# A change to a kernel

A Trainium2 kernel in raw Bass. Each change is traced through the code before it is run; then its result is given, and at the end why.

## The inputs

From the reference program:

~~~python
kernel_name = 'mk_prb_d1_jaxref_r2_836a6c'
~~~

The reference program's inputs, by name, type and shape:

~~~text
L0_attn_x: float32 [8, 1024, 512]
L0_attn_time_decay: float32 [16, 1]
L0_attn_time_first: float32 [16, 1]
L0_attn_time_mix: float32 [1, 1, 512]
L0_attn_Wk: float32 [512, 512]
L0_attn_Wv: float32 [512, 512]
L0_attn_Wr: float32 [512, 512]
L0_attn_Wo: float32 [512, 512]
L0_ffn_weight: float32 [512, 512]
L0_ffn_ln_gamma: float32 [512]
L0_ffn_ln_beta: float32 [512]
~~~

## The kernel

This version passes the check below. Parts that the changes do not touch are left out, as marked.

~~~python
from contextlib import ExitStack
import math
import concourse.bass as bass
from concourse import mybir
F32 = mybir.dt.float32
F32R = mybir.dt.float32r
ALU = mybir.AluOpType
ACT = mybir.ActivationFunctionType
AX = mybir.AxisListType
P = 128
TILE = 512
LN_EPS = 1e-5
# ... lines 13 to 17 left out
POOL_CHUNKS, ACT_CHUNKS = (0, 1), (2, 3)
ROUND = 1.5 * 2.0 ** 23
SLOT_KINDS = ["ffn_own0", "ffn_other0", "mix_own1", "ffn_own1", "ffn_other1", "mix_next0"]
SLOTS = [(kind, ch) for kind in SLOT_KINDS for ch in range(4)]
SLOT_KINDS_B = ["ffn_other0", "ffn_own0", "mix_own1", "ffn_other1", "ffn_own1", "mix_next0"]
SLOTS_B = [(kind, ch) for kind in SLOT_KINDS_B for ch in range(4)]
# ... lines 24 to 26 left out
RING = 4
# ... lines 28 to 30 left out
def mixed_decay_kernel(nc, x, constants, weights, Wf, out):
    B, T, C = x.shape
    CH = C // P
    Q = TILE // P
    HALF = B // 2
    assert (CH, Q, T // TILE, 2 * HALF) == (4, 4, 2, B)
    CHUNKS = 2 * CH
    GROUPS = 3 * CHUNKS
    x_t = x.rearrange("b (t q p) c -> b t p q c", q=Q, p=P)
    out_t = out.rearrange("b (t q p) c -> b t p q c", q=Q, p=P)
# ... lines 41 to 46 stand in the diff
        def sem(name):
            return ctx.enter_context(nc.semaphore(name))
        names = ["k", "v", "r", "o"]
        WH = {n: sb(f"w{n}_hi", [P, CH, C], F32R) for n in names}
        WL = {n: sb(f"w{n}_lo", [P, CH, C], F32R) for n in names}
        WQ = sb("w_ternary", [P, CH, C], F32R)
        X = [sb(f"x{t}", [P, Q, C]) for t in range(2)]
        XN = sb("normed", [P, Q, C])
        ZA = sb("other", [P, Q, C])
        ZB = sb("parked", [P, Q, C])
        U = sb("evacuated", [P, RING, TILE])
        WS = sb("shifted_part", [P, 2, TILE])
        XH = [sb(f"xm_hi{t}", [P, CH, TILE], F32R) for t in range(2)]
        XL = [sb(f"xm_lo{t}", [P, CH, TILE], F32R) for t in range(2)]
        AH = sb("ffn_hi", [P, CH, TILE], F32R)
        AL = sb("ffn_lo", [P, CH, TILE], F32R)
        KV = sb("k_and_kv", [P, 2, 2, TILE])
        E = sb("gate", [P, 2, TILE])
# ... lines 65 to 70 stand in the diff
        tmx1 = sb("one_minus_mix", [P, CH])
        state = sb("state", [P, CH, 2])
        last_x = sb("last_token", [P, CH])
# ... lines 74 to 79 stand in the diff
        am = sb("absmax", [P, 4 * CH])
        mx = sb("absmax_all", [P, 4 * CH])
        sc = sb("scalars", [P, 8])
        eps_k = sb("k_eps", [P, 1])
        round_c = sb("minus_round", [P, 1])
        one_c = sb("one", [P, 1])
        KVR = ctx.enter_context(nc.psum_tensor("kvr", [P, 3, TILE], F32))
        OUT = ctx.enter_context(nc.psum_tensor("out_banks", [P, Q, C], F32))
        TB = ctx.enter_context(nc.psum_tensor("transposed", [P, TILE], F32))
        s_x = [sem(f"x_loaded{t}") for t in range(2)]
        s_xq = [sem(f"first_x_loaded{q}") for q in range(Q)]
# ... lines 91 to 96 stand in the diff
        s_w = [sem(f"w_loaded_{n}") for n in names + ["f"]]
        s_small = sem("small_loaded")
        pe_g = sem("pe_groups")
        pe_t = sem("pe_slots")
# ... lines 101 to 113 left out
        act_u = sem("act_evacuated")
# ... lines 115 to 117 left out
        dve_w = sem("dve_w_lo")
# ... lines 119 to 126 left out
        dve_x = sem("dve_mixed_or_clipped")
        dve_lo = sem("dve_lo")
        dve_mx = sem("dve_absmax_all")
        dve_bn = sem("dve_bn_stats")
        dve_mv = sem("dve_mean_var")
        dve_out = sem("dve_out_banks_added")
# ... lines 133 to 138 stand in the diff
        pool_za = sem("pool_other_normed")
        pool_sum = sem("pool_weight_sum")
        pool_max = sem("pool_gamma")
        STEPS, MIX_STEPS = 9, 3
        CREDIT = 1
# ... lines 144 to 156 stand in the diff
            if ph == "A":
                return CH + 2 * CH * b + sum(kind.startswith("mix") for kind, _ in SLOTS[:n])
            return CH + 2 * CH * HALF + len(SLOTS) * (b - HALF) + n
        def is_split(ph, n):
            return ph != "A" or SLOTS[n][0].startswith("mix")
        def slot_of(ph, n):
            return ("mix_next0", n) if ph == "P" else (SLOTS_B if ph == "B" else SLOTS)[n]
        def first_slot(kind, ph="A"):
            return (SLOTS_B if ph == "B" else SLOTS).index((kind, 0))
        def normed_count(b, ph, kind):
# ... lines 167 to 176 stand in the diff
            return 4 * HALF + 2 * (b - HALF) + ["own1", "next0"].index(tile) + 1
        def stats_place(ph, tile):
            return stats_number(0 if ph == "A" else HALF, ph, tile) % 2
        def steps_before(i, ph):
            return STEPS * i if ph == "A" else STEPS * 4 * HALF + MIX_STEPS * (i - 4 * HALF)
        def bank_use(b, ph, what):
            before = Q * BANK_USES[ph].index(what)
            if ph == "A":
                return 2 * Q * b + before
            return 2 * Q * HALF + 4 * Q * (b - HALF) + before
        def slot_ahead(g, is_last):
            return None if is_last and SLOTS[g][0] == "mix_next0" else g
# ... lines 189 to 195 left out
        def _(sp):
            def load_weight(n):
                i = names.index(n)
                sp.dma_start(RAW[n], weights[i].rearrange("(i p) c -> p i c", p=P)).then_inc(s_w[i], 16)
            sp.dma_start(cst[:, :], constants).then_inc(s_small, 16)
            for q in range(Q):
                sp.dma_start(X[0][:, q, :], x_t[0, 0][:, q, :]).then_inc(s_xq[q], 16)
            for n in "kvr":
                load_weight(n)
            sp.dma_start(ZA[:, :, :], x_t[HALF, 0]).then_inc(s_oth, 16)
            sp.wait_ge(dve_w, CH)
            load_weight("o")
            sp.wait_ge(dve_w, 2 * CH)
            sp.dma_start(X[1][:, :, :], x_t[0, 1]).then_inc(s_x[1], 16)
            def store_ffn_input(b, n):
# ... lines 211 to 226 stand in the diff
                store_ffn_input(b, 13)
                sp.wait_ge(s_xst[0], 16 * b + 16)
                sp.dma_start(X[0][:, :, :], x_t[b + 1, 0]).then_inc(s_x[0], 16)
                for n in range(14, 19):
                    store_ffn_input(b, n)
                if not is_last:
# ... lines 233 to 241 stand in the diff
                sp.wait_ge(dve_out, BANKS + bank_use(b, "A", "attn1") + Q)
                sp.dma_start(scratch_t[b, 1], X[1][:, :, :]).then_inc(s_xst[1], 16)
                sp.wait_ge(s_xst[1], 16 * b + 16)
                sp.dma_start(X[1][:, :, :], x_t[b + 1, 1]).then_inc(s_x[1], 16)
            def load_ffn_input(b, what, ch):
                bb = b - HALF if "other" in what else b
                i = FFN_TILES.index(what)
                before, last = (b, FFN_TILES[i - 1]) if i else (b - 1, FFN_TILES[-1])
                sp.wait_ge(act_u, slots_before(before, "B", first_slot(f"ffn_{last}", "B") + ch) + 1)
                sp.dma_start(ZA[:, ch, :], ffn_in[bb, int(what[-1]), ch]).then_inc(s_fld[ch], 16)
            def batch_b(b, is_last=False):
                for ch in range(CH):
                    load_ffn_input(b, "own0", ch)
                sp.wait_ge(dve_out, BANKS + bank_use(b, "B", "other0") + Q)
                sp.dma_start(out_t[b - HALF, 0], ZB[:, :, :]).then_inc(s_parkst, 16)
                for ch in range(CH):
# ... lines 258 to 263 stand in the diff
                sp.wait_ge(s_xst[0], 16 * b + 16)
                if not is_last:
                    sp.dma_start(X[0][:, :, :], x_t[b + 1, 0]).then_inc(s_x[0], 16)
                for ch in range(1, CH):
                    load_ffn_input(b, "own1", ch)
                sp.wait_ge(dve_out, BANKS + bank_use(b, "B", "other1") + Q)
                sp.dma_start(out_t[b - HALF, 1], ZB[:, :, :]).then_inc(s_parkst, 16)
# ... lines 271 to 276 stand in the diff
                        sp.dma_start(out_t[b, 1][:, q, :], X[1][:, q, :]).then_inc(s_xst[1], 16)
                else:
                    sp.wait_ge(dve_out, BANKS + bank_use(b, "B", "attn1") + Q)
                    sp.dma_start(out_t[b, 1], X[1][:, :, :]).then_inc(s_xst[1], 16)
                sp.wait_ge(s_parkst, 32 * (b - HALF) + 32)
                if not is_last:
                    sp.dma_start(ZB[:, :, :], scratch_t[b - HALF + 1, 0]).then_inc(s_park, 16)
                sp.wait_ge(s_xst[1], 16 * b + (16 * Q if is_last else 16))
                if not is_last:
                    sp.dma_start(X[1][:, :, :], x_t[b + 1, 1]).then_inc(s_x[1], 16)
# ... lines 287 to 292 stand in the diff
                batch_b(b)
            batch_b(B - 1, is_last=True)
        @block.tensor
        def _(pe):
            pe.sem_inc(pe_g, CREDIT)
            pe.sem_inc(pe_rw, BANKS - 1)
            pe.sem_inc(pe_ah, CH)
            def transpose_slot(b, ph, n, src):
                _, ch = slot_of(ph, n)
                bank = first_banks[n] if ph == "P" else TB[:, :]
                for q in range(Q):
                    last = nc.tensor.transpose(bank[:, q * P:(q + 1) * P], src[:, q, ch * P:(ch + 1) * P],
                                               ident[:, :])
                last.then_inc(pe_t, 1)
            pe.wait_ge(pool_id, 2)
            for normed in (pool_xn, act_xn):
                pe.wait_ge(normed, CREDIT)
            for m in range(CH):
                transpose_slot(0, "P", m, XN)
            pe.wait_ge(dve_w, CH)
# ... lines 313 to 322 stand in the diff
                            pe.wait_ge(normed, 2 * b + int(kind[-1]) + 1)
                    else:
                        for normed in (pool_xn, act_xn):
                            pe.wait_ge(normed, CREDIT + normed_count(b, ph, kind))
                transpose_slot(b, ph, n, ZA if "other" in kind else XN)
            def project(b, ph, g):
# ... lines 329 to 331 left out
                if m:
                    pe.wait_ge(dve_w, (m + 1) * CH)
                pe.wait_ge((act_k, dve_kv, act_r)[m], CREDIT + CHUNKS * b + c)
                for ch in range(CH):
                    if j == 0 and m == 0:
                        slot0 = first_slot("mix_own1") if t == 1 else -CH
                        pe.wait_ge(dve_lo, RING + slots_before(b, ph, slot0 + ch) + 1)
# ... lines 339 to 344 left out
            def attn_out(b, ph, t):
                first_bank = bank_use(b, ph, f"attn{t}")
                pe.wait_ge(dve_w, 4 * CH)
                for j in range(CH):
                    pe.wait_ge(dve_rl, RING + CHUNKS * b + 4 * t + j + 1)
# ... lines 350 to 362 left out
            def ffn_out(b, what):
                own_tile = what.startswith("own")
                first_bank = bank_use(b, "B", f"attn{what[-1]}" if own_tile else what)
                start_slot = first_slot(f"ffn_{what}", "B")
                for ch in range(CH):
                    pe.wait_ge(dve_lo, RING + slots_before(b, "any", start_slot + ch) + 1)
                    for q in range(Q):
# ... lines 370 to 373 left out
                        last = nc.tensor.matmul(OUT[:, q, :], AL[:, ch, q * P:(q + 1) * P], WQ[:, ch, :],
# ... lines 375 to 377 left out
                    if ch < CH - 1 or own_tile:
                        last.then_inc(pe_ah, 1)
# ... lines 380 to 386 stand in the diff
                        project(b, ph, g)
                        slot(b, ph, n)
                    else:
                        if n is not None:
# ... lines 391 to 403 left out
            batch(B - 1, "B", is_last=True)
        @block.scalar
        def _(act):
            nc.scalar.preload_act_table_set("natural_log_exp_and_others")
            act.sem_inc(act_k, CREDIT)
            act.sem_inc(act_r, CREDIT)
            def evacuate(b, ph, n):
                kind, ch = slot_of(ph, n)
# ... lines 412 to 434 stand in the diff
                    return
                act.wait_ge(dve_x, splits_before(b, ph, n) + 1)
                if kind.startswith("mix"):
                    t = int(kind[-1])
                    if kind == "mix_own1":
                        act.wait_ge(pe_g, CREDIT + GROUPS * b)
                    elif ph != "P":
                        act.wait_ge(pe_g, CREDIT + GROUPS * b + GROUPS // 2)
                    dst = XH[t][:, ch, :]
                else:
                    t = kind[-1]
                    if kind.startswith("ffn_own") and ch == CH - 1:
                        act.wait_ge(pe_out, bank_use(b, ph, f"other{t}") + Q)
# ... lines 448 to 451 left out
                    dst = AH[:, ch, :]
                nc.scalar.activation(dst, U[:, n % RING, :], ACT.Copy).then_inc(act_h, 1)
            def normalise(b, ph, kind):
                t = int(kind[-1])
                if "other" in kind:
                    tile, dst, src, stats = f"other{t}", ZA, ZA, oth
                else:
                    tile, dst, src, stats = ("own1" if t else "next0"), XN, X[t], own[:, t]
                ffn = kind.startswith("ffn")
                i = 4 * b if kind == "ffn_own0" else stats_number(b, ph, tile)
                act.wait_ge(pool_step, STEPS + steps_before(i, ph) + (STEPS if ffn else MIX_STEPS))
                for q in ACT_CHUNKS:
                    last = nc.scalar.activation(dst[:, q, :], src[:, q, :], ACT.Identity,
# ... lines 465 to 472 stand in the diff
                    nc.scalar.activation(WH[n][:, ch, :], RAW[n][:, ch, :], ACT.Copy).then_inc(hi_w[n], 1)
            act.wait_ge(s_small, 16)
# ... lines 475 to 477 left out
            nc.scalar.activation(decay[:, :], decay[:, :], ACT.Exp, scale=-1.0).then_inc(act_c, 1)
            act.wait_ge(pool_step, STEPS + MIX_STEPS)
            for q in ACT_CHUNKS:
                last = nc.scalar.activation(XN[:, q, :], X[0][:, q, :], ACT.Identity,
                                            bias=own[:, 0, 1, q:q + 1], scale=own[:, 0, 0, q:q + 1])
# ... lines 483 to 490 left out
            act.wait_ge(dve_w, 3 * CH)
            def exp_k(b, c):
                act.wait_ge(pe_g, CREDIT + GROUPS * b + 3 * c + 1)
                act.wait_ge(dve_rl, CHUNKS * b + c + 1)
                nc.scalar.activation(KV[:, c % 2, 0, :], KVR[:, 0, :], ACT.Exp).then_inc(act_k, 1)
            def exp_r(b, c):
                act.wait_ge(pe_g, CREDIT + GROUPS * b + 3 * c + 3)
                nc.scalar.activation(E[:, c % 2, :], KVR[:, 2, :], ACT.Exp, scale=-1.0).then_inc(act_r, 1)
                act.wait_ge(act_r, CREDIT + CHUNKS * b + c + 1)
                nc.scalar.activation(E[:, c % 2, :], E[:, c % 2, :], ACT.Ln, bias=one_c[:, :]).then_inc(act_le, 1)
            def ln_sums(b, c):
                act.wait_ge(dve_sum, CREDIT + CHUNKS * b + c + 1)
                nc.scalar.activation(KV[:, c % 2, 0, :], KV[:, c % 2, 0, :], ACT.Ln,
                                     bias=eps_k[:, :]).then_inc(act_ls, 1)
            def quotient(b, c):
                act.wait_ge(dve_l, CHUNKS * b + c + 1)
                nc.scalar.activation(E[:, c % 2, :], E[:, c % 2, :], ACT.Exp, scale=-1.0).then_inc(act_y, 1)
            def rwkv_hi(b, ph, c):
# ... lines 509 to 512 left out
                elif t == 1:
                    act.wait_ge(pe_out, bank_use(b, ph, "attn0") + Q)
# ... lines 515 to 518 left out
                nc.scalar.activation(RH[:, j, :], KV[:, c % 2, 1, :], ACT.Copy).then_inc(act_rh, 1)
            def batch(b, ph, is_last=False, last_a=False):
                last = None
                for g in range(GROUPS):
                    c, m = divmod(g, 3)
                    n = slot_ahead(g, is_last)
                    part1_first = ahead_of_part2(n)
                    if part1_first:
                        evacuate(b, ph, n)
                    if last is not None:
                        high_part(b, ph, last)
# ... lines 530 to 538 stand in the diff
                            ln_sums(b, c - 1)
                            if c == CH:
                                quotient(b, c - 1)
                                rwkv_hi(b, ph, c - 1)
                    elif m == 1 and c and c != CH:
                        quotient(b, c - 1)
                    elif m == 2:
# ... lines 546 to 554 left out
                if last is not None:
# ... lines 556 to 558 left out
                if last_a:
                    act.wait_ge(dve_q, 3)
                    for i in range(CH):
                        nc.scalar.activation(WQ[:, i, :], ZB[:, i, :], ACT.Sign,
                                             bias=round_c[:, :]).then_inc(act_q, 1)
                elif ph == "A":
                    normalise(b + 1, ph, "ffn_own0")
# ... lines 566 to 572 stand in the diff
        @block.vector
        def _(dve):
            V = nc.vector
            dve.sem_inc(dve_kv, CREDIT)
            dve.sem_inc(dve_sum, CREDIT)
            dve.sem_inc(dve_rl, RING)
            dve.sem_inc(dve_lo, RING)
            dve.sem_inc(dve_out, BANKS)
# ... lines 581 to 586 stand in the diff
                if not first:
                    dve.wait_ge(pool_step, STEPS + steps_before(i - 1, ph))
                    dve.wait_ge(dve_mv, i)
                for q in range(Q):
                    if first:
                        dve.wait_ge(s_xq[q], 16)
                    last = V.bn_stats(bnst[:, q, :], src[:, q, :])
                last.then_inc(dve_bn, 1)
                dve.wait_ge(dve_bn, i + 1)
                dve.sem_inc(dve_past, 1)
                for q in range(Q):
# ... lines 598 to 600 left out
            V.tensor_scalar(tmx1[:, :], tmx[:, :], -1.0, 1.0, ALU.mult, ALU.add).then_inc(dve_c, 1)
            stats_of(0, X[0], 0, "A", first=True)
            def tile_stats(b, ph, tile, is_last):
                if tile == "next0":
                    if is_last:
                        return
                    dve.wait_ge(s_x[0], 16 * b + 16)
                    src = X[0]
                elif tile == "own1":
                    dve.wait_ge(s_x[1], 16 * b + 16)
                    src = X[1]
                else:
                    dve.wait_ge(s_oth, 32 * b + 16 * (int(tile[-1]) + 1))
                    src = ZA
                stats_of(stats_number(b, ph, tile), src, stats_place(ph, tile), ph)
            def mix_or_clip(b, ph, n):
                kind, ch = slot_of(ph, n)
# ... lines 618 to 624 stand in the diff
                        V.tensor_tensor(U[:, r, 0:1], U[:, r, 0:1], last_x[:, ch:ch + 1], ALU.add)
                    V.tensor_tensor(U[:, r, 1:TILE], U[:, r, 1:TILE], WS[:, w, 0:TILE - 1],
                                    ALU.add).then_inc(dve_x, 1)
                elif ph == "A":
                    if n == 0:
                        dve.wait_ge(dve_mx, b + 1)
                    col = n if n < first_slot("mix_own1") else n - CH
                    V.tensor_reduce(am[:, col:col + 1], U[:, r, :], AX.X, ALU.max,
                                    apply_absolute_value=True).then_inc(dve_lo, 1)
                else:
                    V.tensor_scalar(U[:, r, :], U[:, r, :], sc[:, 4:5], sc[:, 3:4], ALU.min,
                                    ALU.max).then_inc(dve_x, 1)
            def low_part(b, ph, n):
# ... lines 638 to 646 left out
                V.tensor_tensor(lo, U[:, n % RING, :], hi.bitcast(F32), ALU.subtract).then_inc(dve_lo, 1)
            def weight_lo(n, chunks=range(CH)):
                for ch in chunks:
                    dve.wait_ge(hi_w[n], ch + 1)
                    V.tensor_tensor(WL[n][:, ch, :], RAW[n][:, ch, :], WH[n][:, ch, :].bitcast(F32),
                                    ALU.subtract).then_inc(dve_w, 1)
            dve.wait_ge(s_w[0], 16)
            for ch in range(CH):
                V.tensor_copy(WH["k"][:, ch, :], RAW["k"][:, ch, :]).then_inc(hi_w["k"], 1)
# ... lines 656 to 663 left out
            def ternary_sum():
                dve.wait_ge(s_w[4], 16)
                V.tensor_reduce(sc[:, 0:1], ZB[:, :, :], AX.XY, ALU.add,
                                apply_absolute_value=True).then_inc(dve_q, 1)
            def quantise():
                dve.wait_ge(pool_sum, 1)
                V.tensor_scalar(sc[:, 2:3], sc[:, 1:2], 1.0 / (C * C), None, ALU.mult).then_inc(dve_s, 1)
                dve.wait_ge(dve_s, 2)
                V.tensor_scalar(sc[:, 3:4], sc[:, 2:3], FFN_EPS, None, ALU.add).then_inc(dve_s, 1)
                dve.wait_ge(dve_s, 3)
                V.reciprocal(sc[:, 4:5], sc[:, 3:4]).then_inc(dve_q, 1)
                dve.wait_ge(dve_q, 2)
                V.tensor_scalar(ZB[:, :, :], ZB[:, :, :], sc[:, 4:5], ROUND, ALU.mult, ALU.add).then_inc(dve_q, 1)
            dve.wait_ge(act_c, 2)
            def clamp_k(b, c):
                dve.wait_ge(act_k, CREDIT + CHUNKS * b + c + 1)
                V.tensor_scalar(KV[:, c % 2, 0, :], KV[:, c % 2, 0, :], math.exp(K_CLAMP), None,
                                ALU.min).then_inc(dve_min, 1)
            def recurrence(b, c):
                t, j = divmod(c, CH)
                kv = KV[:, c % 2]
                dve.wait_ge(pe_g, CREDIT + GROUPS * b + 3 * c + 2)
                dve.wait_ge(dve_min, CHUNKS * b + c + 1)
                V.tensor_tensor(kv[:, 1, :], kv[:, 0, :], KVR[:, 1, :], ALU.mult).then_inc(dve_kv, 1)
                dve.wait_ge(dve_sum, CREDIT + CHUNKS * b + c)
# ... lines 689 to 693 left out
                for i in range(2):
                    if i == 1:
                        dve.wait_ge(dve_kv, CREDIT + CHUNKS * b + c + 1)
# ... lines 697 to 702 left out
                V.scalar_tensor_tensor(kv, kv, first[:, j:j + 1], S[:, :, 0:TILE], ALU.mult,
                                       ALU.add).then_inc(dve_sum, 1)
            def denominator(b, c):
                dve.wait_ge(act_ls, CHUNKS * b + c + 1)
                V.tensor_tensor(E[:, c % 2, :], E[:, c % 2, :], KV[:, c % 2, 0, :], ALU.add).then_inc(dve_l, 1)
            def rwkv(b, c):
                dve.wait_ge(act_y, CHUNKS * b + c + 1)
                V.tensor_tensor(KV[:, c % 2, 1, :], KV[:, c % 2, 1, :], E[:, c % 2, :], ALU.mult).then_inc(dve_rw, 1)
            def rwkv_lo(b, c):
                dve.wait_ge(act_rh, CHUNKS * b + c + 1)
                V.tensor_tensor(RL[:, c % CH, :], KV[:, c % 2, 1, :], RH[:, c % CH, :].bitcast(F32),
                                ALU.subtract).then_inc(dve_rl, 1)
            def add_out(b, ph, what, banks=None):
                use = bank_use(b, ph, what)
                t = int(what[-1])
# ... lines 718 to 724 stand in the diff
                for q in range(Q) if banks is None else banks:
                    dve.wait_ge(pe_out, use + q + 1)
                    V.tensor_tensor(tile[:, q, :], tile[:, q, :], OUT[:, q, :], ALU.add).then_inc(dve_out, 1)
            STATS_AT = {4: "own1", 16: "next0"}
            ADDS_AT = {5: [("other0", [0])], 6: [("other0", [1])], 7: [("other0", [2, 3])],
                       17: [("other1", [0])], 18: [("other1", [1])], 19: [("other1", [2, 3])]}
            def batch(b, ph, is_last=False, last_a=False):
                last = None
                for g in range(GROUPS):
                    c, m = divmod(g, 3)
                    n = slot_ahead(g, is_last)
# ... lines 736 to 743 left out
                    if last is not None:
                        low_part(b, ph, last)
                    for what, banks in (ADDS_AT.get(g, ()) if ph == "B" else ()):
# ... lines 747 to 749 left out
                    if n is not None and not part1_first:
                        mix_or_clip(b, ph, n)
                    last = n
                    if g == ATTN0_AFTER - 1:
# ... lines 754 to 763 stand in the diff
                        clamp_k(b, c)
                        if c:
                            denominator(b, c - 1)
                            if c == CH:
                                rwkv(b, c - 1)
                                rwkv_lo(b, c - 1)
                                if ph == "A":
                                    tile_stats(b, ph, "other1", is_last)
                                add_out(b, ph, "attn0")
                    elif m == 1:
# ... lines 774 to 779 left out
                if last is not None:
                    low_part(b, ph, last)
                rwkv(b, CHUNKS - 1)
                rwkv_lo(b, CHUNKS - 1)
                if ph == "A" and not last_a:
# ... lines 785 to 790 stand in the diff
            def largest(b):
                dve.wait_ge(dve_lo, RING + slots_before(b, "A", first_slot("mix_next0")))
                V.tensor_tensor(mx[:, :], mx[:, :], am[:, :], ALU.max).then_inc(dve_mx, 1)
            def gamma():
                largest(HALF - 1)
                dve.wait_ge(dve_mx, HALF + 1)
                V.tensor_reduce(sc[:, 5:6], mx[:, :], AX.X, ALU.max).then_inc(dve_s, 1)
            def scales():
                dve.wait_ge(pool_max, 1)
                V.scalar_tensor_tensor(sc[:, 7:8], sc[:, 6:7], 1.0 / QB, sc[:, 2:3], ALU.mult,
                                       ALU.mult).then_inc(dve_s, 1)
# ... lines 802 to 807 stand in the diff
            with dve.Fori(0, HALF - 1) as b:
                batch(b, "A")
            batch(HALF - 1, "A", last_a=True)
            with dve.Fori(HALF, B - 1) as b:
                batch(b, "B")
            batch(B - 1, "B", is_last=True)
        @block.gpsimd
# ... lines 815 to 820 stand in the diff
                            pattern=[[-1, P]], channel_multiplier=1).then_inc(pool_id, 1)
            def step(i, ph, k, instruction):
                instruction.then_inc(pool_step, 1)
                pool.wait_ge(pool_step, STEPS + steps_before(i, ph) + k)
                pool.sem_inc(pool_past, 1)
            def mix_scale(i, ph, r, dst):
                mean, var = mv[:, r, :, 0], mv[:, r, :, 1]
                pool.wait_ge(dve_mv, i + 1)
                pool.sem_inc(pool_past, 1)
                G.tensor_scalar(st[:, 5, :], mean, -1.0, 0.0, ALU.mult, ALU.add)
# ... lines 831 to 841 stand in the diff
            def normalise(dst, src, stats, ffn, done, chunks=POOL_CHUNKS):
                pool.sem_inc(pool_past, 1)
                for q in chunks:
                    last = G.tensor_scalar(dst[:, q, :], src[:, q, :], stats[:, 2 * ffn, q:q + 1],
                                           stats[:, 2 * ffn + 1, q:q + 1], ALU.mult, ALU.add)
                last.then_inc(done, 1)
            pool.wait_ge(dve_c, 1)
            mix_scale(0, "A", 0, own[:, 0])
            normalise(XN, X[0], own[:, 0], 0, pool_xn)
            ffn_scale(0, 0, own[:, 0])
            pool.wait_ge(s_w[1], 16)
            for ch in range(CH):
                G.tensor_copy(WH["v"][:, ch, :], RAW["v"][:, ch, :]).then_inc(hi_w["v"], 1)
            pool.wait_ge(pe_t, CH)
            normalise(XN, X[0], own[:, 0], 1, pool_xn, range(Q))
            pool.wait_ge(s_w[3], 16)
            for ch in range(CH):
                G.tensor_copy(WH["o"][:, ch, :], RAW["o"][:, ch, :]).then_inc(hi_w["o"], 1)
            def call(b, tile):
                return stats_number(b, "A", tile), stats_place("A", tile)
            def mix_call(b, ph, tile):
# ... lines 863 to 869 stand in the diff
                pool.wait_ge(pe_t, slots_before(b, "A", first_slot("ffn_own0") + CH))
                normalise(XN, X[1], own[:, 1], 0, pool_xn)
                ffn_scale(*call(b, "own1"), own[:, 1])
                pool.wait_ge(pe_t, slots_before(b, "A", first_slot("mix_own1") + CH))
                normalise(XN, X[1], own[:, 1], 1, pool_xn)
                other(b, "other1")
                mix_scale(*mix_call(b, "A", "next0"), own[:, 0])
                pool.wait_ge(pe_t, slots_before(b, "A", first_slot("ffn_own1") + CH))
                normalise(XN, X[0], own[:, 0], 0, pool_xn)
                if not is_last:
                    ffn_scale(*call(b, "next0"), own[:, 0])
# ... lines 881 to 894 stand in the diff
            batch_a(HALF - 1, is_last=True)
            pool.wait_ge(dve_q, 1)
            G.partition_all_reduce(sc[:, 1:2], sc[:, 0:1], P, bass.bass_isa.ReduceOp.add).then_inc(pool_sum, 1)
            pool.wait_ge(dve_s, 1)
            G.partition_all_reduce(sc[:, 6:7], sc[:, 5:6], P, bass.bass_isa.ReduceOp.max).then_inc(pool_max, 1)
            with pool.Fori(HALF, B - 1) as b:
                batch_b(b)
            batch_b(B - 1, is_last=True)
_X, _WEIGHTS, _FFN = "L0_attn_x", ["L0_attn_Wk", "L0_attn_Wv", "L0_attn_Wr", "L0_attn_Wo"], "L0_ffn_weight"
def kernel(**inputs):
# ... lines 905 to 909 left out
    C = x.shape[2]
# ... lines 911 to 925 left out
~~~

## The check

Each version is built for the chip and then run in the instruction-level simulator with its race detector on. The run must end, and the outputs must be finite and agree with the reference within bounds. A version can fail by a data race, a semaphore race, a deadlock, NaN or inf, wrong values, a read of memory that it has not written, or a refusal by the build. The simulator fills memory that was never written with NaN and refuses most reads of bytes that still belong to an earlier tile.

## Change 1, to the kernel above

~~~diff
--- before.py
+++ after.py
@@ -41,6 +41,7 @@
     scratch = nc.dram_tensor("attn_scratch", (HALF, T, C), F32, kind="Internal").ap()
     scratch_t = scratch.rearrange("b (t q p) c -> b t p q c", q=Q, p=P)
     ffn_in = nc.dram_tensor("ffn_input", (B, 2, CH, P, TILE), F32, kind="Internal").ap()
+    inv_row = nc.dram_tensor("mix_over_ffn", (HALF, 2, TILE), F32, kind="Internal").ap()
     with ExitStack() as ctx:
         def sb(name, shape, dt=F32):
             return ctx.enter_context(nc.sbuf_tensor(name, shape, dt))
@@ -65,6 +66,8 @@
         S = sb("scans", [P, 2, TILE + 1])
         RH = sb("rwkv_hi", [P, CH, TILE], F32R)
         RL = sb("rwkv_lo", [P, CH, TILE], F32R)
+        BC = sb("mix_over_ffn_row", [P, TILE])
+        PLAIN = ZB
         ident = sb("ident", [P, P])
         cst = sb("constants", [P, 5 * CH])
         tmx, gam, bet, decay, first = (cst[:, i * CH:(i + 1) * CH] for i in range(5))
@@ -74,6 +77,10 @@
         bnst = sb("bn_stats", [P, Q, 6])
         mv = sb("mean_var", [P, 2, Q, 2])
         half_neg = sb("minus_half", [P, Q])
+        half_pos = sb("half", [P, Q])
+        inv = sb("mix_over_ffn_stat", [P, 2, Q])
+        gamb = sb("gamma_beta", [P, CH])
+        betb = sb("beta_beta", [P, CH])
         st = sb("stat_work", [P, 6, Q])
         own = sb("own_stats", [P, 2, 4, Q])
         oth = sb("other_stats", [P, 4, Q])
@@ -91,6 +98,10 @@
         s_xst = [sem(f"x_stored{t}") for t in range(2)]
         s_oth = sem("other_loaded")
         s_fst = [sem(f"ffn_input_stored{r}") for r in range(RING)]
+        s_plain = [sem(f"plain_input_stored{ch}") for ch in range(CH)]
+        s_inv = [sem(f"row_stored{t}") for t in range(2)]
+        s_bc = sem("row_loaded")
+        s_mix = sem("mix_input_loaded")
         s_fld = [sem(f"ffn_input_loaded{ch}") for ch in range(CH)]
         s_park = sem("parked_loaded")
         s_parkst = sem("parked_stored")
@@ -133,6 +144,8 @@
         dve_s = sem("dve_scalars")
         pool_id = sem("pool_ident")
         pool_step = sem("pool_steps")
+        pool_inv = sem("pool_row")
+        pool_v = sem("pool_mix_input")
         dve_past = sem("dve_past_wait")
         pool_past = sem("pool_past_wait")
         pool_xn = sem("pool_normed")
@@ -144,13 +157,10 @@
         BANKS = 4
         def slots_before(b, ph, n):
             return n if ph == "P" else CH + len(SLOTS) * b + n
-        def transposed_before(b, ph, n):
-            if ph != "B":
-                return slots_before(b, ph, n)
-            return (CH + len(SLOTS) * HALF + 2 * CH * (b - HALF)
-                    + sum(kind.startswith("mix") for kind, _ in SLOTS[:n]))
         def ffn_stores_before(b, n):
-            return CH * b + sum(kind.startswith("ffn") for kind, _ in SLOTS[n % RING:n:RING])
+            return 2 * b + sum(kind.startswith("ffn_own") for kind, _ in SLOTS[n % RING:n:RING])
+        def mixes_before(b, n):
+            return 2 * CH * (b - HALF) + sum(kind.startswith("mix") for kind, _ in SLOTS_B[:n])
         def splits_before(b, ph, n):
             if ph == "P":
                 return n
@@ -167,10 +177,6 @@
             if ph == "A":
                 return 4 * b + [k for k in SLOT_KINDS if "other" not in k].index(kind) + 1
             return 4 * HALF + 2 * (b - HALF) + ["mix_own1", "mix_next0"].index(kind) + 1
-        def last_normed(b, ph, t):
-            if ph == "A":
-                return normed_count(b, ph, f"ffn_own{t}")
-            return normed_count(b, ph, "mix_own1") - (1 - t)
         def stats_number(b, ph, tile):
             if ph == "A":
                 return 4 * b + STATS_ORDER.index(tile) + 1
@@ -211,16 +217,25 @@
                 kind, ch = SLOTS[n]
                 bb = b + HALF if "other" in kind else b
                 sp.wait_ge(act_u, slots_before(b, "A", n) + 1)
-                sp.dma_start(ffn_in[bb, int(kind[-1]), ch], U[:, n % RING, :]).then_inc(s_fst[n % RING], 16)
+                if "other" in kind:
+                    sp.dma_start(ffn_in[bb, int(kind[-1]), ch], PLAIN[:, ch, :]).then_inc(s_plain[ch], 16)
+                else:
+                    sp.dma_start(ffn_in[bb, int(kind[-1]), ch], U[:, n % RING, :]).then_inc(s_fst[n % RING], 16)
+            def store_row(b, t):
+                sp.wait_ge(pool_inv, 2 * b + t + 1)
+                sp.dma_start(inv_row[b, t].rearrange("(q p) -> p q", p=P), inv[:, t, :],
+                             allow_slow_non_contiguous=True).then_inc(s_inv[t], 16)
+            def load_mix_input(b, t):
+                sp.dma_start(XN[:, :, :], ffn_in[b, t].rearrange("c p n -> p c n")).then_inc(s_mix, 16)
+                sp.dma_start(BC[:, :], inv_row[b - HALF, t].rearrange("(o n) -> o n", o=1)
+                             .to_broadcast([P, TILE])).then_inc(s_bc, 16)
             def batch_a(b, is_last=False):
                 for n in range(7):
-                    if b == 0 and n == CH:
-                        sp.wait_ge(dve_w, 4 * CH)
-                        sp.dma_start(ZB[:, :, :], Wf.rearrange("(i p) c -> p i c", p=P)).then_inc(s_w[4], 16)
                     store_ffn_input(b, n)
                 sp.wait_ge(pe_t, slots_before(b, "A", first_slot("ffn_other0") + CH))
                 sp.dma_start(ZA[:, :, :], x_t[b + HALF, 1]).then_inc(s_oth, 16)
                 store_ffn_input(b, 7)
+                store_row(b, 0)
                 store_ffn_input(b, 12)
                 sp.wait_ge(dve_out, BANKS + bank_use(b, "A", "attn0") + Q)
                 sp.dma_start(scratch_t[b, 0], X[0][:, :, :]).then_inc(s_xst[0], 16)
@@ -233,9 +248,14 @@
                     sp.wait_ge(pe_t, slots_before(b, "A", first_slot("ffn_other1") + CH))
                     sp.dma_start(ZA[:, :, :], x_t[b + HALF + 1, 0]).then_inc(s_oth, 16)
                 store_ffn_input(b, 19)
+                store_row(b, 1)
                 if is_last:
                     for r in range(RING):
-                        sp.wait_ge(s_fst[r], 16 * CH * HALF)
+                        sp.wait_ge(s_fst[r], 16 * 2 * HALF)
+                        sp.wait_ge(s_plain[r], 16 * 2 * HALF)
+                    sp.dma_start(ZB[:, :, :], Wf.rearrange("(i p) c -> p i c", p=P)).then_inc(s_w[4], 16)
+                    for t in range(2):
+                        sp.wait_ge(s_inv[t], 16 * HALF + 16)
                     sp.wait_ge(pe_t, slots_before(b, "A", first_slot("ffn_other1") + CH))
                     for ch in range(CH):
                         sp.dma_start(ZA[:, ch, :], ffn_in[0, 0, ch]).then_inc(s_fld[ch], 16)
@@ -258,6 +278,9 @@
                     load_ffn_input(b, "other1", ch)
                 sp.wait_ge(s_parkst, 32 * (b - HALF) + 16)
                 sp.dma_start(ZB[:, :, :], scratch_t[b - HALF, 1]).then_inc(s_park, 16)
+                if not is_last:
+                    sp.wait_ge(pool_v, mixes_before(b, first_slot("mix_own1") + CH))
+                    load_mix_input(b + 1, 0)
                 sp.wait_ge(dve_out, BANKS + bank_use(b, "B", "attn0") + Q)
                 sp.dma_start(out_t[b, 0], X[0][:, :, :]).then_inc(s_xst[0], 16)
                 load_ffn_input(b, "own1", 0)
@@ -271,6 +294,9 @@
                 if not is_last:
                     for ch in range(CH):
                         load_ffn_input(b + 1, "other0", ch)
+                if not is_last:
+                    sp.wait_ge(pool_v, mixes_before(b, len(SLOTS)))
+                    load_mix_input(b + 1, 1)
                 if is_last:
                     for q in range(Q):
                         sp.wait_ge(dve_out, BANKS + bank_use(b, "B", "attn1") + q + 1)
@@ -287,6 +313,8 @@
             for b in range(HALF - 1):
                 batch_a(b)
             batch_a(HALF - 1, is_last=True)
+            sp.wait_ge(pe_t, slots_before(HALF - 1, "A", len(SLOTS)))
+            load_mix_input(HALF, 1)
             sp.wait_ge(act_q, CH)
             sp.dma_start(ZB[:, :, :], scratch_t[0, 0]).then_inc(s_park, 16)
             for b in range(HALF, B - 1):
@@ -313,10 +341,7 @@
             pe.wait_ge(act_u, CH)
             def slot(b, ph, n):
                 kind, ch = slot_of(ph, n)
-                if ph == "B" and ch == 0:
-                    pe.wait_ge(act_u, slots_before(b, ph, n - 2 * CH))
-                else:
-                    pe.wait_ge(act_u, slots_before(b, ph, n))
+                pe.wait_ge(act_u, slots_before(b, ph, n))
                 if n % CH == 0:
                     if "other" in kind:
                         for normed in (pool_za, act_za):
@@ -380,7 +405,7 @@
             def batch(b, ph, is_last=False, is_first=False):
                 for g in range(GROUPS):
                     n = slot_ahead(g, is_last)
-                    if n is not None and ph == "B" and not SLOTS_B[n][0].startswith("mix"):
+                    if ph == "B":
                         n = None
                     late = g == ATTN0_AFTER or (is_first and g < 2 * CH)
                     if late and n is not None:
@@ -412,23 +437,35 @@
                 bank = first_banks[n] if ph == "P" else TB[:, :]
                 m = slots_before(b, ph, n)
                 mix = kind.startswith("mix")
-                if mix or ph != "B":
-                    act.wait_ge(pe_t, transposed_before(b, ph, n) + 1)
+                if ph != "B":
+                    act.wait_ge(pe_t, m + 1)
                 act.wait_ge(dve_lo, m + (RING - 1 if mix else 1))
                 r = n % RING
                 if ph == "A":
                     act.wait_ge(s_fst[r], 16 * ffn_stores_before(b, n))
-                if mix:
+                if mix and ph == "B":
+                    act.wait_ge(pool_v, mixes_before(b, n) + 1)
+                    nc.scalar.activation(WS[:, n % 2, :], U[:, r, :], ACT.Copy,
+                                         scale=tmx1[:, ch:ch + 1]).then_inc(act_u, 1)
+                elif mix:
                     nc.scalar.activation(U[:, r, :], bank, ACT.Copy, scale=tmx[:, ch:ch + 1])
                     nc.scalar.activation(WS[:, n % 2, :], bank, ACT.Copy,
                                          scale=tmx1[:, ch:ch + 1]).then_inc(act_u, 1)
                 elif ph == "A":
+                    if "other" in kind:
+                        act.wait_ge(dve_w, 4 * CH)
+                        act.wait_ge(s_plain[ch], 16 * (2 * b + int(kind[-1])))
+                        nc.scalar.activation(PLAIN[:, ch, :], bank, ACT.Copy)
                     nc.scalar.activation(U[:, r, :], bank, ACT.Identity, bias=bet[:, ch:ch + 1],
                                          scale=gam[:, ch:ch + 1]).then_inc(act_u, 1)
                 else:
                     act.wait_ge(s_fld[ch], 16 * (CH * (b - HALF) + FFN_TILES.index(kind[4:]) + 1))
-                    nc.scalar.activation(U[:, r, :], ZA[:, ch, :], ACT.Copy,
-                                         scale=sc[:, 2:3]).then_inc(act_u, 1)
+                    if "other" in kind:
+                        nc.scalar.activation(U[:, r, :], ZA[:, ch, :], ACT.Copy,
+                                             scale=sc[:, 2:3]).then_inc(act_u, 1)
+                    else:
+                        nc.scalar.activation(U[:, r, :], ZA[:, ch, :], ACT.Identity, bias=betb[:, ch:ch + 1],
+                                             scale=gamb[:, ch:ch + 1]).then_inc(act_u, 1)
             def high_part(b, ph, n):
                 kind, ch = slot_of(ph, n)
                 if not is_split(ph, n):
@@ -465,8 +502,7 @@
                                                 bias=stats[:, 2 * ffn + 1, q:q + 1],
                                                 scale=stats[:, 2 * ffn, q:q + 1])
                 last.then_inc(act_za if "other" in kind else act_xn, 1)
-            NORMALISE_AT = {"A": {2: "ffn_other0", 6: "mix_own1", 14: "ffn_other1", 18: "mix_next0"},
-                            "B": {6: "mix_own1", 18: "mix_next0"}}
+            NORMALISE_AT = {2: "ffn_other0", 6: "mix_own1", 14: "ffn_other1", 18: "mix_next0"}
             def weight_hi(n):
                 act.wait_ge(s_w[names.index(n)], 16)
                 for ch in range(CH):
@@ -530,9 +566,8 @@
                     if n is not None and not part1_first:
                         evacuate(b, ph, n)
                     last = n
-                    kind = NORMALISE_AT[ph].get(g)
-                    if kind is not None and not (is_last and kind == "mix_next0"):
-                        normalise(b, ph, kind)
+                    if ph == "A" and g in NORMALISE_AT:
+                        normalise(b, ph, NORMALISE_AT[g])
                     if m == 0:
                         exp_k(b, c)
                         if c:
@@ -566,7 +601,7 @@
             with act.Fori(0, HALF - 1) as b:
                 batch(b, "A")
             batch(HALF - 1, "A", last_a=True)
-            act.wait_ge(dve_s, 2)
+            act.wait_ge(dve_s, 6)
             with act.Fori(HALF, B - 1) as b:
                 batch(b, "B")
             batch(B - 1, "B", is_last=True)
@@ -581,6 +616,7 @@
             V.memset(eps_k[:, :], K_EPS)
             V.memset(round_c[:, :], -ROUND)
             V.memset(one_c[:, :], 1.0)
+            V.memset(half_pos[:, :], 0.5)
             V.memset(half_neg[:, :], -0.5).then_inc(dve_c, 1)
             V.memset(mx[:, :], 0.0).then_inc(dve_mx, 1)
             def stats_of(i, src, place, ph, first=False):
@@ -618,7 +654,17 @@
                 m = slots_before(b, ph, n)
                 r, w = n % RING, n % 2
                 dve.wait_ge(act_u, m + 1)
-                if kind.startswith("mix"):
+                if kind.startswith("mix") and ph == "B":
+                    scale = tmx[:, ch:ch + 1]
+                    if kind.endswith("0"):
+                        V.tensor_copy(last_x[:, ch:ch + 1], WS[:, n % 2, TILE - 1:TILE])
+                        V.tensor_scalar(U[:, r, 0:1], U[:, r, 0:1], scale, None, ALU.mult)
+                    else:
+                        V.scalar_tensor_tensor(U[:, r, 0:1], U[:, r, 0:1], scale, last_x[:, ch:ch + 1],
+                                               ALU.mult, ALU.add)
+                    V.scalar_tensor_tensor(U[:, r, 1:TILE], U[:, r, 1:TILE], scale, WS[:, n % 2, 0:TILE - 1],
+                                           ALU.mult, ALU.add).then_inc(dve_x, 1)
+                elif kind.startswith("mix"):
                     if kind.endswith("0"):
                         V.tensor_copy(last_x[:, ch:ch + 1], WS[:, w, TILE - 1:TILE])
                     else:
@@ -718,7 +764,9 @@
                 if what.startswith("attn"):
                     tile = X[t]
                     for normed in (pool_xn, act_xn):
-                        dve.wait_ge(normed, CREDIT + last_normed(b, ph, t))
+                        dve.wait_ge(normed, CREDIT + (4 * HALF if ph == "B" else normed_count(b, ph, f"ffn_own{t}")))
+                    if ph == "B":
+                        dve.wait_ge(s_x[t], 16 * (b + t))
                 else:
                     tile = ZB
                     dve.wait_ge(s_park, 32 * (b - HALF) + 16 * t + 16)
@@ -754,10 +802,8 @@
                         low_part(b, ph, last)
                         last = None
                         rwkv_lo(b, c - 1)
-                    if g in STATS_AT:
+                    if ph == "A" and g in STATS_AT:
                         tile_stats(b, ph, STATS_AT[g], is_last)
-                    if last_a and g == 17:
-                        ternary_sum()
                     if last_a and g == 21:
                         gamma()
                     if m == 0:
@@ -785,6 +831,7 @@
                     tile_stats(b + 1, ph, "other0", is_last)
                     largest(b)
                 if last_a:
+                    ternary_sum()
                     quantise()
                     scales()
                 add_out(b, ph, "attn1")
@@ -802,6 +849,8 @@
                 dve.wait_ge(dve_s, 4)
                 V.tensor_scalar(sc[:, 4:5], sc[:, 7:8], QB - FFN_EPS, None, ALU.mult)
                 V.tensor_scalar(sc[:, 3:4], sc[:, 7:8], -QB + FFN_EPS, None, ALU.mult).then_inc(dve_s, 1)
+                V.tensor_scalar(gamb[:, :], gam[:, :], sc[:, 2:3], None, ALU.mult)
+                V.tensor_scalar(betb[:, :], bet[:, :], sc[:, 2:3], None, ALU.mult).then_inc(dve_s, 1)
                 dve.wait_ge(dve_s, 5)
             tile_stats(0, "A", "other0", False)
             weight_lo("o")
@@ -815,6 +864,8 @@
         def _(pool):
             G = nc.gpsimd
             pool.sem_inc(pool_step, STEPS)
+            for t in range(2):
+                pool.sem_inc(s_inv[t], 16)
             G.memset(ident[:, :], 0.0).then_inc(pool_id, 1)
             pool.wait_ge(pool_id, 1)
             G.affine_select(out=ident[:, :], in_=ident[:, :], compare_op=ALU.not_equal, fill=1.0, base=0,
@@ -831,11 +882,15 @@
                 step(i, ph, 1, G.tensor_scalar(st[:, 0, :], var, 1.0, LN_EPS, ALU.mult, ALU.add))
                 step(i, ph, 2, G.tensor_tensor(dst[:, 0, :], st[:, 0, :], half_neg[:, :], ALU.pow))
                 step(i, ph, 3, G.tensor_tensor(dst[:, 1, :], st[:, 5, :], dst[:, 0, :], ALU.mult))
-            def ffn_scale(i, r, dst):
+            def ffn_scale(i, r, dst, row=None):
                 var = mv[:, r, :, 1]
                 step(i, "A", 4, G.tensor_tensor(st[:, 1, :], var, dst[:, 0, :], ALU.mult))
                 step(i, "A", 5, G.tensor_tensor(st[:, 2, :], st[:, 1, :], dst[:, 0, :], ALU.mult))
                 step(i, "A", 6, G.tensor_scalar(st[:, 3, :], st[:, 2, :], 1.0, FFN_LN_EPS, ALU.mult, ALU.add))
+                if row is not None:
+                    b, t = row
+                    pool.wait_ge(s_inv[t], 16 * b + 16)
+                    G.tensor_tensor(inv[:, t, :], st[:, 3, :], half_pos[:, :], ALU.pow).then_inc(pool_inv, 1)
                 step(i, "A", 7, G.tensor_tensor(st[:, 4, :], st[:, 3, :], half_neg[:, :], ALU.pow))
                 step(i, "A", 8, G.tensor_tensor(dst[:, 2, :], st[:, 4, :], dst[:, 0, :], ALU.mult))
                 step(i, "A", STEPS, G.tensor_tensor(dst[:, 3, :], st[:, 5, :], dst[:, 2, :], ALU.mult))
@@ -863,7 +918,7 @@
                 return stats_number(b, ph, tile), ph, stats_place(ph, tile)
             def other(b, tile):
                 mix_scale(*mix_call(b, "A", tile), oth)
-                ffn_scale(*call(b, tile), oth)
+                ffn_scale(*call(b, tile), oth, (b, int(tile[-1])))
                 normalise(ZA, ZA, oth, 1, pool_za)
             def batch_a(b, is_last=False):
                 mix_scale(*mix_call(b, "A", "own1"), own[:, 1])
@@ -881,14 +936,18 @@
                     pool.wait_ge(pe_t, slots_before(b, "A", len(SLOTS)))
                     normalise(XN, X[0], own[:, 0], 1, pool_xn)
                     other(b + 1, "other0")
+            def mix_input(b, n):
+                kind, ch = SLOTS_B[n]
+                tile = 2 * (b - HALF) + (kind == "mix_next0") + 1
+                if ch == 0:
+                    pool.wait_ge(s_mix, 16 * tile)
+                    pool.wait_ge(s_bc, 16 * tile)
+                pool.wait_ge(dve_lo, slots_before(b, "B", n) + 1)
+                G.tensor_tensor(U[:, n % RING, :], XN[:, ch, :], BC[:, :], ALU.mult).then_inc(pool_v, 1)
             def batch_b(b, is_last=False):
-                mix_scale(*mix_call(b, "B", "own1"), own[:, 1])
-                pool.wait_ge(pe_t, transposed_before(b, "B", first_slot("mix_own1")))
-                normalise(XN, X[1], own[:, 1], 0, pool_xn)
-                if not is_last:
-                    mix_scale(*mix_call(b, "B", "next0"), own[:, 0])
-                    pool.wait_ge(pe_t, transposed_before(b, "B", first_slot("mix_own1") + CH))
-                    normalise(XN, X[0], own[:, 0], 0, pool_xn)
+                for n in range(len(SLOTS_B)):
+                    if SLOTS_B[n][0] == "mix_own1" or (SLOTS_B[n][0] == "mix_next0" and not is_last):
+                        mix_input(b, n)
             other(0, "other0")
             with pool.Fori(0, HALF - 1) as b:
                 batch_a(b)
~~~

### Trace

1. Hunks in order.
 - DRAM `inv_row` [HALF,2,TILE].
 - SBUF `BC`, `half_pos`, `inv`, `gamb`, `betb`; `PLAIN = ZB`.
 - Semaphores `s_plain[4]`, `s_inv[2]`, `s_bc`, `s_mix`, `pool_inv`, `pool_v`.
 - Helpers: `transposed_before` and `last_normed` go, `ffn_stores_before` counts own slots only, `mixes_before` is new.
 - SP: "other" stores come from `PLAIN`; `store_row` and `load_mix_input` are added; the Wf load moves to the end of phase A.
 - PE: no transposes in phase B.
 - ACT: B mix reads U and writes WS; A "other" also writes PLAIN; B "own" uses `gamb`/`betb`; no B normalise; waits `dve_s` 6.
 - DVE: B mix fuses the tmx scale; `add_out` waits change; no B stats; `ternary_sum` moves; `gamb`/`betb` are written.
 - Pool: a 16 credit on `s_inv`, the row power, and `mix_input` in place of the B normalise.

2. Space. The large tensors per partition: WH and WL 64 KiB, WQ 8, X 16, XN/ZA/ZB 24, U 8, WS 4, XH/XL 32, AH/AL 16, KV 8, E 4, S 4104 B, RH/RL 16. That is 204 KiB + 8 B. BC makes 206 KiB + 8 B = 210952 B. Small tensors: ident 512, cst 80, tmx1 16, state 32, last_x 16, bnst 96, mv 64, the two halves 32, inv 32, gamb/betb 32, st 96, own 128, oth 64, am/mx 128, sc 32, three constants 12 = 1372 B. The total is 212324 B against 208 KiB = 212992 B. Padding each to 32 B adds about 220 B and still fits. The Trainium skill's SBUF page gives that 208 KiB only as approximate. A RAW tensor of its own would overflow the base too, so RAW must alias these.

3. Algebra. `normalise` with ffn=1 yields `z*dst2+dst3`, with `dst2 = st4*dst0` and `st4 = st3^-0.5`. The mix-normalised value is therefore plain times `st3^0.5`, which is what `inv` holds. Token order: `(q p) -> p q` puts inv[p,t,q] at q*128+p, and transposes write columns `q*P:(q+1)*P`. They agree. XN [P,4,512] accepts "p c n" since C = TILE = 512.

4. Is PLAIN free at each write? ACT waits `s_plain[ch] >= 16*(2*b + t)`: 0 for (0,0), 16 for (0,1), 32 for (1,0), which is exactly the earlier stores of that ch. The old weight in ZB is covered by `act.wait_ge(dve_w, 4 * CH)`. DVE reaches `weight_lo("o")` before its loop, so no cycle arises. The store waits for `act_u`, raised by the activation after the PLAIN one on the strict-FIFO ScalarE; the A mix pair signals the same way.

5. U stores. `ffn_stores_before(b,4)` = 2b+1 (slot 0), n=12 gives 2b+1, n=16 gives 2b+2, n=0 gives 2b. Each ring place stores slot r and slot 12+r. The final wait 16*2*HALF matches for both `s_fst` and `s_plain`, so the later Wf load overwrites a drained ZB.

6. Rows. `pool_inv` order is (0,0)=1, (0,1)=2, (1,0)=3, matching 2b+t+1. Pool waits `s_inv[t] >= 16*b+16`: at b=0 its own credit, then each finished store. Could the mixed updaters race? The pool credit precedes the pool's row operation, whose `pool_inv` gates the DMA, so every increment is ordered. The skill's DMA page says a DMA semaphore must be 0 at first DMA use; this one is 16. The arithmetic remains a multiple of 16 and every wait counts it, but that warning leaves some risk. The SP final wait 16*HALF+16 equals credit plus HALF stores.

7. `half_pos` is set before `half_neg` on DVE, whose `dve_c` the pool waits for. `ALU.pow` on Pool already serves half_neg.

8. XN/BC loads. The first is (HALF,1), after `pe_t` reaches all phase A transposes. Those transposes waited for both normalise writers. Its DRAM sources were finished by the `s_plain` and `s_inv` waits. Batch b loads (b+1,0) after `pool_v >= 8(b-HALF)+4` and (b+1,1) after +8. Pool waits 16*tile with tile = 1 for own1 and 2 for next0, then 3. Each load begins after all readers of the previous one, so no two share the semaphore in flight. (HALF,0) needs no load: the last A batch mixes it from X[0], leaving `last_x` for slot 8.

9. U in phase B. For slot m the pool waits `dve_lo >= m+1`; with the RING credit, slot m-4 has had its low part, which follows its high part. ACT waits `pool_v >= mixes_before+1` before reading U; DVE overwrites U only after `act_u`. WS keeps the `m + RING - 1` wait, so slot m-2 is finished. DVE's result is U*tmx + shifted WS, the same as phase A. Column 0 and columns 1 onward are disjoint.

10. FFN in B. "own" batches b>=HALF were stored plain and receive `gamb`/`betb`; "other" batches were stored with gamma and receive `sc[:,2:3]`. Both match. `dve_s` runs gamma 1, quantise 2 and 3, scales 4, 5, then betb 6. ACT waits 6, and nothing DVE does before that needs ACT work past this wait; Sign needs only `dve_q` 3.

11. Does the moved `ternary_sum` deadlock? Wf waits on stores through slot 19 and the row, all reachable before DVE's tail. The pool waits `dve_q` 1 and then `dve_s` 1, both arriving. Wf is not needed in ZB earlier.

12. X in B. `add_out` waits 4*HALF+CREDIT, the full phase A normalise count (last is mix_next0). It also waits `s_x[t] >= 16*(b+t)`: X[0] has b counted loads because the first used `s_xq`; X[1] has b+1. This replaces the removed stats waits.

13. SP progress in B. The `pool_v` +4 wait needs slot 7's low part and an XN load already issued; nothing for slots 8 to 11 sits later in SP order. The park load for tile 1 is issued before it. The +8 wait needs slot 19, whose ZA loads precede it. For the last batch both loads are skipped, as are pool slots 20 to 23.

14. `pe_t` in B: ACT skips it, and printed pool and SP waits on it are phase A only. PE issues no slots, so the old `act_u` waits go too. PE lines 391 to 403 are left out; the printed `n = None` feeds them.

15. Forecast: no fault stands. The riskiest access is the DMA refill of XN during phase B, closed by `sp.wait_ge(pool_v, mixes_before(...))`. Remaining doubt lies in the credited DMA semaphore and the narrow SBUF margin. A pass is expected.

Verdict before the run: it passes the check (chance of passing: 82 in 100).

### Result

The version passed the check. It also gave the right result on a Trainium2 chip.

## Why change 1 passed

A near version was refused by the build:

~~~text
ValueError: Your last dimension for mix_over_ffn ap.ap=[[1, 128], [128, 4]] isn't contiguous! This results in O(n) DMAs for 1 element each. Fix or silence with `dma_start(..., allow_slow_non_contiguous=True)` or `with nc.allow_non_contiguous_dma(reason=...)`, which add [1, 1] padding
  line 205, in mixed_decay_kernel: @block.sync
  line 319, in _: batch_a(b)
  line 244, in batch_a: store_row(b, 0)
  line 230, in store_row: sp.dma_start(inv_row[b, t].rearrange("(q p) -> p q", p=P), inv[:, t, :]).then_inc(s_inv[t], 16)
~~~

From that version to this one (the hunks that bear on the fault; 8 others are left out):

~~~diff
--- before.py
+++ after.py
@@ -228,5 +224,6 @@
             def store_row(b, t):
                 sp.wait_ge(pool_inv, 2 * b + t + 1)
-                sp.dma_start(inv_row[b, t].rearrange("(q p) -> p q", p=P), inv[:, t, :]).then_inc(s_inv[t], 16)
+                sp.dma_start(inv_row[b, t].rearrange("(q p) -> p q", p=P), inv[:, t, :],
+                             allow_slow_non_contiguous=True).then_inc(s_inv[t], 16)
             def load_mix_input(b, t):
                 sp.dma_start(XN[:, :, :], ffn_in[b, t].rearrange("c p n -> p c n")).then_inc(s_mix, 16)
~~~

The easiest break is the row store. The change writes `inv[:, t, :]`, one value per partition and q, into a flat DRAM row through `rearrange("(q p) -> p q", p=P)`. That makes the last dimension step 128 elements.

The near version had the same access without the flag, and the build refused it at `store_row(b, 0)`: "Your last dimension for mix_over_ffn ap.ap=[[1, 128], [128, 4]] isn't contiguous!". Here `allow_slow_non_contiguous=True` accepts the slow form. The deciding rule is a builder check, taken from the message. The DMA page says only that such a dimension lowers to one descriptor per element, so correctness does not depend on the flag. The near version stopped at the build, so its other differences were not run.

The values stay right because element q*128+p matches the columns `q * P:(q + 1) * P` that the transposes write. The row is read back only after `sp.wait_ge(s_inv[t], 16 * HALF + 16)`. The refill of XN and BC during phase B is held by `sp.wait_ge(pool_v, mixes_before(b, first_slot("mix_own1") + CH))` and by the wait on `mixes_before(b, len(SLOTS))`. PLAIN is kept from overwriting an unfinished store by `act.wait_ge(s_plain[ch], 16 * (2 * b + int(kind[-1])))`.

The trace in hindsight. The forecast was right. Steps 4, 6, 8, 9 and 12 decided it, closing the PLAIN, row, XN, U and X reuse. The recount agrees: 212324 B in step 2 with 220 B of padding, 2b+1 and 2b+2 in step 5, `dve_s` reaching 6 in step 10, and b and b+1 loads in step 12. Step 3 checked only the token order of the row store; no step asked whether the builder accepts a strided last dimension, which the flag settles here. Step 2's aliasing of RAW, step 4's "old weight in ZB" and step 14's PE loop rest partly on left-out lines. The result settles the space doubt. The correct chip run shows no harm from the 16 credit on `s_inv`, although the DMA page asks for 0 at first use.

To carry over. When a change adds a DMA whose rearranged DRAM side has a strided last dimension, check that the call carries the builder's non-contiguous allowance, then check the element order and the completion wait separately.
